# PSUM banks and their ordering for the closing w2 products of a three-layer CIN kernel in raw Bass

A Trainium2 kernel in raw Bass, reviewed for correctness before it was run.

## The reference

~~~python
import numpy as np
import jax
import jax.numpy as jnp
def _softmax(x, axis=-1):
    return jax.nn.softmax(x, axis=axis)
def _gelu(x):
    return jax.nn.gelu(x, approximate=True)
def _silu(x):
    return jax.nn.silu(x)
def _sigmoid(x):
    return jax.nn.sigmoid(x)
def _layernorm(x, axis=-1, eps=1e-05):
    m = jnp.mean(x, axis=axis, keepdims=True)
    v = jnp.var(x, axis=axis, keepdims=True)
    return (x - m) / jnp.sqrt(v + eps)
def _scatter_add(tgt, idx, src, axis=0):
    return tgt.at[idx].add(src)
def _segment_sum(src, seg, n):
    return jax.ops.segment_sum(src, seg, n)
kernel_name = 'mk_rec_standalone_d1_rec_r8_11a73a'
def setup_inputs(seed: int=0):
    np.random.seed(seed)
    _w = jnp.asarray
    def _rec_inputs():
        import jax
        import jax.numpy as jnp
        _rk = jax.random.key(seed)
        r_x = -0.000611745 + 1.00059 * jax.random.normal(jax.random.fold_in(_rk, 1), (512, 39, 16), jnp.float32)
        return r_x
    r_x = _rec_inputs()
    def _L0_rec_setup():
        import jax, jax.numpy as jnp
        import numpy as np
        F0 = 39
        CIN_SIZES = [128, 128, 128]
        B, D = (512, 16)
        def _cin_forward(x, weights, biases):
            x0 = x
            xk = x
            fields = [F0] + CIN_SIZES
            outs = []
            for idx, s in enumerate(CIN_SIZES):
                fk = fields[idx]
                w = weights[idx].reshape(F0, fk, s)
                out = jnp.einsum('bid,bjd,ijs->bsd', x0, xk, w) + biases[idx][None, :, None]
                outs.append(out)
                xk = out
            res = jnp.concatenate(outs[1:], axis=1)
            return jnp.sum(res, axis=-1)
        key = jax.random.key(seed)
        ks = jax.random.split(key, 7)
        fields = [F0] + CIN_SIZES
        inp = {'x': jax.random.normal(ks[0], (B, F0, D), dtype=jnp.float32)}
        for i, s in enumerate(CIN_SIZES):
            m = fields[i] * F0
            inp[f'w{i}'] = jax.random.normal(ks[1 + 2 * i], (m, s), dtype=jnp.float32) * (2.0 / (m + s)) ** 0.5
            inp[f'b{i}'] = jax.random.normal(ks[2 + 2 * i], (s,), dtype=jnp.float32) * 0.02
        return inp
    _L0_rec_all = _L0_rec_setup()
    _L0_rec_in = {k: v for k, v in _L0_rec_all.items() if k in ('w0', 'b0', 'w1', 'b1', 'w2', 'b2')}
    del _L0_rec_all
    return {'r_x': r_x, 'L0_rec_w0': _L0_rec_in['w0'], 'L0_rec_b0': _L0_rec_in['b0'], 'L0_rec_w1': _L0_rec_in['w1'], 'L0_rec_b1': _L0_rec_in['b1'], 'L0_rec_w2': _L0_rec_in['w2'], 'L0_rec_b2': _L0_rec_in['b2']}
def reference(r_x, L0_rec_w0, L0_rec_b0, L0_rec_w1, L0_rec_b1, L0_rec_w2, L0_rec_b2):
    import jax
    import jax.numpy as jnp
    def _L0_rec_ref(x, w0, b0, w1, b1, w2, b2):
        import jax, jax.numpy as jnp
        import numpy as np
        F0 = 39
        CIN_SIZES = [128, 128, 128]
        B, D = (512, 16)
        def _cin_forward(x, weights, biases):
            x0 = x
            xk = x
            fields = [F0] + CIN_SIZES
            outs = []
            for idx, s in enumerate(CIN_SIZES):
                fk = fields[idx]
                w = weights[idx].reshape(F0, fk, s)
                out = jnp.einsum('bid,bjd,ijs->bsd', x0, xk, w) + biases[idx][None, :, None]
                outs.append(out)
                xk = out
            res = jnp.concatenate(outs[1:], axis=1)
            return jnp.sum(res, axis=-1)
        return _cin_forward(x, [w0, w1, w2], [b0, b1, b2])
    y = _L0_rec_ref(r_x, L0_rec_w0, L0_rec_b0, L0_rec_w1, L0_rec_b1, L0_rec_w2, L0_rec_b2)
    return y
_drawn_inputs = setup_inputs
def setup_inputs(seed=0):
    import zlib
    import numpy as np
    out = dict(_drawn_inputs(seed))
    spreads = {}
    factors = {'L0_rec_b0': 3.951}
    for name, (base, spread) in spreads.items():
        noise = np.random.default_rng([zlib.crc32(name.encode()), seed]).standard_normal(out[name].shape)
        drawn = base * np.exp(spread * noise) if base else spread * noise
        out[name] = jnp.asarray(drawn.astype(out[name].dtype))
    for name, factor in factors.items():
        out[name] = (out[name] * factor).astype(out[name].dtype)
    return out
~~~

## The kernel before

This version failed with a data race:

~~~text
PsumBankConflict: PSUM bank conflict (core 0): DVE READ(bankv0) and the earlier PE WRITE(bankv0) both use PSUM bank 0, partitions 0-31, and nothing orders them: the earlier instruction is PE instruction #2448 and engine DVE is only synchronized with PE instructions through #2433. Two engines may not access one 2048-byte PSUM bank within the same 32-partition quadrant at the same time, reads included and whether or not their bytes overlap (here partitions 0-127 on PE and 0-127 on DVE): the bank is one single-ported RAM per partition and the hardware does not arbitrate. On trn2 the NEFF runs to completion and NRT reports TRAINIUM_NC_ERROR_TYPE_PSUM_COLLISION (NRT_EXEC_COMPLETED_WITH_ERR, code 1004), a colliding read can return corrupted data and a colliding Activation or DVE write is mostly dropped; measured for every pairing of a PE write, an Activation read or write and a DVE read or write in one block, clean across quadrants and across banks. Order the two with a semaphore wait, or put them on different banks. (neuron-cc's scheduler fences such pairs, in a pass concourse does not run; Tile serializes the accesses to each PSUM bank.)
Prior Instruction I-5708 :  PE Matmult out=[dt.float32@bankv0_set:[[512, 128], [1, 256]]] in=[dt.float32r@h0h0_set+256:[[512, 128], [1, 256]], dt.float32r@w0l_set+128:[[896, 128], [1, 128]]] start_tensor_calc=False stop_tensor_calc=False tile_size=(128, 128) tile_position=(0, 0)  update:S[g_used]++1
[cut]
~~~

~~~python
import concourse.bass as bass
from concourse import mybir
from contextlib import ExitStack
B, F, D, S = 512, 39, 16, 128
P = 128
N = B * D
NT = N // P
TG = 4
NG = NT // TG
GN = TG * P
BT = P // D
BG = TG * BT
PG = 2
SHIFTS = F // 2 + 1
SC = P // F
NCH = -(-SHIFTS // SC)
ROWS = [F * min(SC, SHIFTS - SC * c) for c in range(NCH)]
R = F * SC
XB = [(0, 4), (4, NCH)]
QI = 4
NQ = -(-F // QI)
WIDE = [min(QI, F - QI * k) for k in range(NQ)]
GQ = TG * NQ
VQ = [1, 3, 6, 8]
SQ = [0, 2, 4, 5, 7, 9]
NV, NS = len(VQ), len(SQ)
VOPS = QI * NV
ACC, SUM, RAW = 0, QI, 2 * QI
BIAS = RAW + WIDE[SQ[-1]]
SLOTS = BIAS + 1
ADDS = NS - 3
FOLD = 3
GC = F + 1
RING = 3
VBODY, SBODY = NV * TG * PG, NS * TG * PG
PAIRS_U, ROUND_U, SPLIT_U, LAYER0_U, SPACE = -3, 0, 3, 8, 4
def chunk_steps(u0):
    return {(u0 + SPACE * c) % GQ: (c, 1 if u0 + SPACE * c >= 0 else 2) for c in range(NCH)}
def early(u0):
    return [c for c in range(NCH) if u0 + SPACE * c < 0]
H0_ROUND_AT, H0_SPLIT_AT = 34, 36
FOLD_AT = [3, 6, 8]
INTO_G_AT = 1
COPY_G_AT = 4
BLOCKS_AT = 3
SUM_AT = [4, 5, 7]
HB = B // 2
HG = NG // 2
W2P = [0, QI, NCH] + list(range(NCH + QI, F, QI)) + [F]
W2N = len(W2P) - 1
W2E = 2
W2S = max(k for k in range(W2N) if S * W2P[k] <= NCH * GN)
W2F = min(k for k in range(W2N) if W2P[k] >= F - W2P[W2S])
GR = 8
LATE = [1, 12]
LATE_COPY = [4, 15]
LATE_FOLD = [1, 3, 5]
W2_ROUND_U = {8: 0, 13: 1, 37: 3, 38: 2}
W2_SPLIT_U = {13: 0, 17: 1}
G_ROUND_U = {0: 0, 1: 1, 4: 2, 5: 3, 12: 4, 16: 5}
G_SPLIT_U = {5: 0, 6: 1, 9: 2, 10: 3, 17: 4, 21: 5}
W2_ROUND_I = {6: 4, 9: 5, 14: 6, 17: 7, 22: 8, 25: 9}
def last_use(index, ring, body):
    bank = index % ring
    same = [j for j in range(index) if j % ring == bank]
    return same[-1] if same else max(j for j in range(body) if j % ring == bank) - body
def build(nc, xt2, xn, w0p, w0q, w1, w2, b0, b1, b2, mask, ident, out):
    f32 = mybir.dt.float32
    f32r = mybir.dt.float32r
    ALU = mybir.AluOpType
    ACT = mybir.ActivationFunctionType
    AX = mybir.AxisListType
    ctx = ExitStack()
    with ctx:
        def sb(name, shape, dt=f32):
            return ctx.enter_context(nc.sbuf_tensor(name, shape, dt))
        def pb(name):
            return ctx.enter_context(nc.psum_tensor(name, [P, 512], f32))
        def sem(name):
            return ctx.enter_context(nc.semaphore(name))
        w0h = sb("w0h", [P, NCH, S], f32r)
        w0l = sb("w0l", [P, NCH, S], f32r)
        wh = sb("wh", [P, F * S], f32r)
        wl = sb("wl", [P, F * S], f32r)
        xa = [sb(f"xa{p}", [R, GN]) for p in range(2)]
        xb = sb("xb", [P, NCH, GN])
        xg = [sb(f"xg{p}", [P, TG, F]) for p in range(2)]
        xs = [sb(f"xs{p}", [P, TG, 2, F]) for p in range(2)]
        zf = [sb(f"zf{p}", [R, GN]) for p in range(2)]
        zh = [sb(f"zh{p}", [P, GN], f32r) for p in range(2)]
        zl = [sb(f"zl{p}", [P, GN], f32r) for p in range(2)]
        h0h = [sb(f"h0h{p}", [P, GN], f32r) for p in range(2)]
        h0l = [sb(f"h0l{p}", [P, GN], f32r) for p in range(2)]
        prod = sb("prod", [P, NS - 1, QI * S])
        slots = [sb(f"slots{p}", [P, SLOTS, S]) for p in range(2)]
        h1 = sb("h1", [P, S])
        h1h = sb("h1h", [P, S], f32r)
        h1l = sb("h1l", [P, S], f32r)
        xblk = [sb(f"xblk{p}", [P, 2, GC, BT], f32r) for p in range(2)]
        gg = [sb(f"gg{p}", [P, GC, BG]) for p in range(2)]
        G = sb("G", [P, NG, GC, BG])
        b0c = sb("b0c", [P, 1])
        b2c = sb("b2c", [P, 1])
        b2d = sb("b2d", [P, 1])
        msk = sb("msk", [P, BT])
        idn = sb("idn", [P, P])
        one = sb("one", [P, 1])
        def staged(rows, g, n):
            return G[0:rows, g:g - (-n // (GC * BG)), :, :].rearrange("p g c b -> p (g c b)")[:, 0:n]
        w0a, w0b, w0f = (staged(R, g, NCH * S).rearrange("p (c s) -> p c s", c=NCH) for g in range(3))
        w1f = staged(P, NG + (-F * S // (GC * BG)), F * S)
        w2f = xb[:, :, :].rearrange("p c n -> p (c n)")
        y1s, y2s = (s[:, :, :].rearrange("p c s -> p (c s)")[:, 0:B] for s in slots)
        osb = prod
        gh = [b[:, n * HB:(n + 1) * HB] for b in (h0h[0], *zh, h0h[1]) for n in range(2)]
        gl = [b[:, n * HB:(n + 1) * HB] for b in (h0l[0], *zl, h0l[1]) for n in range(2)]
        bankv = [pb(f"bankv{n}") for n in range(RING)]
        banks = [pb(f"banks{n}") for n in range(RING)]
        bankh = pb("bankh")
        bankg = pb("bankg")
        s_const = sem("const_loaded")
        s_w0in = sem("w0_loaded")
        s_w1in = [sem(f"w1_loaded{k}") for k in range(0, NQ, 2)]
        s_w2in = [sem(f"w2_loaded{n}") for n in range(2)]
        s_x = [sem(f"x_loaded{p}") for p in range(2)]
        s_xp = [sem(f"x_pairs_loaded{n}") for n in range(len(XB))]
        s_w0 = sem("w0_split")
        s_wh = sem("w_rounded")
        s_wl = sem("w_split")
        s_wv = sem("w2_rounded_by_vector")
        s_b2 = sem("b2_scaled")
        s_z = sem("pairs_made")
        s_zh = sem("pairs_rounded")
        s_zl = sem("pairs_split")
        s_l0 = sem("pairs_used")
        s_h0h = sem("h0_rounded")
        s_h0l = sem("h0_split")
        s_t = sem("quad_ready")
        s_v = sem("products_added")
        s_s = sem("quad_multiplied")
        s_q = sem("products_summed")
        s_f = sem("tile_folded")
        s_xs = sem("x_split")
        s_xk = sem("blocks_ready")
        s_mk = sem("constants_ready")
        s_g = sem("g_ready")
        s_ge = sem("g_copied")
        s_gs = [sem(f"g_stored{p}") for p in range(2)]
        s_gh = sem("g_rounded")
        s_gl = sem("g_split")
        s_gp = sem("g_split_by_gpsimd")
        s_gu = sem("g_used")
        s_yc = sem("y_halves_copied")
        s_yt = sem("y_turned")
        s_yo = sem("y_copied")
        s_out = sem("y_stored")
        block = ctx.enter_context(nc.Block())
        def bodies(eng, body):
            body(0, True, False)
            with eng.Fori(1, NG // PG - 1) as r:
                body(r, False, False)
            body(NG // PG - 1, False, True)
        def turns(r):
            for p in range(PG):
                for q in range(TG):
                    g = r * PG + p
                    yield g, p, q, g * TG + q, p * TG + q
        def columns(k):
            return slice(QI * S * k, QI * S * k + S * WIDE[k])
        def w2_staged(k):
            lo, hi = (S * (i - (k >= W2S) * W2P[W2S]) for i in W2P[k:k + 2])
            return w2f[:, lo:hi]
        def w2_split(k):
            c = slice(S * W2P[k], S * W2P[k + 1])
            if k < W2E:
                return tuple(w[:, :, :].rearrange("p c s -> p (c s)")[:, c] for w in (w0h, w0l))
            return wh[:, c], wl[:, c]
        def last_quad(k):
            return (NT - 1) * NQ + (W2P[k + 1] - 1) // QI + 1
        def half(ap):
            return ap.rearrange("p (g b) -> p g b", b=BG)
        def by_gpsimd(m):
            return m >= F and m % 6 == 0
        def earlier_by_gpsimd(m):
            return sum(by_gpsimd(n) for n in range(m))
        def w1_pair(k):
            return slice(QI * S * k, columns(min(k + 1, NQ - 1)).stop)
        @block.sync
        def _(sp):
            def load_pairs(col, p, n):
                x0 = xt2[0:F, bass.ds(col, GN)]
                lo, hi = XB[n]
                for s in range(SC):
                    if n == 0:
                        sp.dma_start(xa[p][s * F:(s + 1) * F, :], x0).then_inc(s_xp[n], 16)
                    m = min(hi, -(-(SHIFTS - s) // SC)) - lo
                    sp.dma_start(xb[s * F:(s + 1) * F, lo:lo + m, :],
                                 bass.AP(x0.tensor, x0.offset + (s + SC * lo) * N, [[N, F], [SC * N, m], [1, GN]])
                                 ).then_inc(s_xp[n], 16)
            def load_columns(tile, p):
                sp.dma_start(xg[p][:, :, :], xn[:, bass.ds(tile, TG), :]).then_inc(s_x[p], 16)
            load_pairs(0, 0, 0)
            load_pairs(0, 0, 1)
            load_columns(0, 0)
            for n, (lo, hi) in enumerate(XB):
                sp.wait_ge(s_z, hi)
                load_pairs(GN, 1, n)
            load_columns(TG, 1)
            def body(r, first, last):
                for p in range(PG):
                    g = r * PG + p
                    col, tile, before = (v if isinstance(v, int) else sp.snap(v)
                                         for v in ((g + 2) * GN, (g + 1) * TG, g - 1))
                    if not (first and p == 0):
                        if first:
                            sp.wait_ge(s_wl, NQ)
                        sp.wait_ge(s_ge, g * TG)
                        sp.dma_start(G[:, bass.ds(before, 1), :, :], gg[1 - p][:, :, :]).then_inc(s_gs[1 - p], 16)
                        if not (last and p == PG - 1):
                            load_columns(tile, 1 - p)
                    if not last:
                        for n, (lo, hi) in enumerate(XB):
                            sp.wait_ge(s_z, (g + 1) * NCH + hi)
                            load_pairs(col, p, n)
                    elif p == 0:
                        sp.wait_ge(s_z, NG * NCH)
                        sp.dma_start(w2f[:, 0:S * W2P[W2S]], w2[:, 0:S * W2P[W2S]]).then_inc(s_w2in[0], 16)
            bodies(sp, body)
            sp.wait_ge(s_wl, NQ + W2F)
            sp.dma_start(w2f[:, 0:S * (F - W2P[W2S])], w2[:, S * W2P[W2S]:S * F]).then_inc(s_w2in[1], 16)
            sp.wait_ge(s_ge, NT)
            sp.dma_start(G[:, NG - 1:NG, :, :], gg[(NG - 1) % 2][:, :, :]).then_inc(s_gs[(NG - 1) % 2], 16)
            for bt in range(B // P):
                sp.wait_ge(s_yo, bt + 1)
                sp.dma_start(out[bt * P:(bt + 1) * P, :], osb[:, bt, 0:2 * S]).then_inc(s_out, 16)
            sp.wait_ge(s_out, 16 * (B // P))
        @block.scalar
        def _(act):
            act.dma_start(w0a, w0p).then_inc(s_w0in, 16)
            act.dma_start(w0b, w0q).then_inc(s_w0in, 16)
            act.dma_start(b0c[:, :], b0).then_inc(s_const, 16)
            act.dma_start(b2c[:, :], b2).then_inc(s_const, 16)
            for p in range(2):
                act.dma_start(slots[p][:, BIAS, :], b1.partition_broadcast(P)).then_inc(s_const, 16)
            act.dma_start(msk[:, :], mask).then_inc(s_const, 16)
            act.dma_start(idn[:, :], ident).then_inc(s_const, 16)
            for k in range(0, NQ, 2):
                act.dma_start(w1f[:, w1_pair(k)], w1[:, w1_pair(k)]).then_inc(s_w1in[k // 2], 16)
            def round_pairs(g, c, p):
                e = (p + c) % 2
                act.wait_ge(s_z, g * NCH + (c + 1))
                if not (isinstance(g, int) and g == 0 and c < 2):
                    act.wait_ge(s_l0, g * NCH + (c - 1))
                nc.scalar.activation(zh[e][0:ROWS[c], :], zf[e][0:ROWS[c], :], ACT.Copy).then_inc(s_zh, 1)
            def round_h0(g, p):
                act.wait_ge(s_l0, (g + 1) * NCH)
                nc.scalar.activation(h0h[p][:, :], bankh[:, :], ACT.Identity,
                                     bias=b0c[:, 0:1]).then_inc(s_h0h, 1)
            def copy_g(t, ti):
                q, p = ti % TG, ti // TG % 2
                act.wait_ge(s_g, t + 1)
                nc.scalar.activation(gg[p][:, :, q * BT:(q + 1) * BT],
                                     bankg[:, 0:GC * BT].rearrange("p (c b) -> p c b", b=BT),
                                     ACT.Copy).then_inc(s_ge, 1)
            def round_w1(k):
                act.wait_ge(s_w1in[k // 2], 16)
                nc.scalar.activation(wh[:, columns(k)], w1f[:, columns(k)], ACT.Copy).then_inc(s_wh, 1)
            act.wait_ge(s_mk, 3)
            nc.scalar.activation(b2d[:, :], one[:, :], ACT.Identity).then_inc(s_b2, 1)
            act.wait_ge(s_w0, 1)
            nc.scalar.activation(w0h[0:R, :, :], w0f, ACT.Copy).then_inc(s_w0, 1)
            for c in range(NCH):
                round_pairs(0, c, 0)
                if c >= NCH - 3:
                    round_w1(c - (NCH - 3))
            act.wait_ge(s_const, 16 * 6)
            round_h0(0, 0)
            for k in range(3, NQ):
                round_w1(k)
            for c in early(ROUND_U):
                round_pairs(1, c, 1)
            act.wait_ge(s_b2, 1)
            nc.scalar.mul(b2d[:, :], b2c[:, :], float(D)).then_inc(s_b2, 1)
            def round_w2(k):
                if k >= W2E:
                    act.wait_ge(s_t, last_quad(k))
                else:
                    act.wait_ge(s_l0, NG * NCH)
                act.wait_ge(s_w2in[k >= W2S], 16)
                nc.scalar.activation(w2_split(k)[0], w2_staged(k), ACT.Copy).then_inc(s_wh, 1)
            def round_g(m):
                h, i = m // F, m % F
                if i == 0:
                    act.wait_ge(s_gs[0], 16 * (h + 1) * HG // 2)
                    act.wait_ge(s_gs[1], 16 * (h + 1) * HG // 2)
                if m >= GR:
                    act.wait_ge(s_gu, m - GR + 1)
                nc.scalar.activation(half(gh[m % GR]), G[:, h * HG:(h + 1) * HG, i, :],
                                     ACT.Copy).then_inc(s_gh, 1)
            def body(r, first, last):
                for g, p, q, t, ti in turns(r):
                    if q == 0:
                        act.wait_ge(s_x[p], (r + 1) * 16)
                    for k in range(NQ):
                        u = q * NQ + k
                        if k in SQ:
                            n = SQ.index(k)
                            act.wait_ge(s_t, g * GQ + (u + 1))
                            if n == 0 and not (first and ti == 0):
                                act.wait_ge(s_v, t * VOPS + (QI - VOPS))
                            elif n < NS - 1 and not (first and ti == 0):
                                act.wait_ge(s_q, t * ADDS + (max(n - 1, 1) - ADDS))
                            elif n == NS - 1 and not (first and ti < 2):
                                act.wait_ge(s_f, t * FOLD + (1 - 2 * FOLD))
                            bank = banks[(ti * NS + n) % RING]
                            for m in range(WIDE[k]):
                                i = QI * k + m
                                to = prod[:, n, m * S:(m + 1) * S] if n < NS - 1 else slots[ti % 2][:, RAW + m, :]
                                a = nc.scalar.activation(to, bank[:, m * S:(m + 1) * S], ACT.Copy,
                                                         scale=xg[p][:, q, i:i + 1])
                            a.then_inc(s_s, 1)
                        c, ahead = chunk_steps(ROUND_U).get(u, (0, 0))
                        if ahead and not (last and p + ahead >= PG):
                            round_pairs(g + ahead, c, (p + ahead) % 2)
                        if u == H0_ROUND_AT and not (last and p == PG - 1):
                            round_h0(g + 1, 1 - p)
                        if last and p == PG - 1 and W2_ROUND_U.get(u, 1) % 2 == 0:
                            round_w2(W2_ROUND_U[u])
                        if last and p == PG - 1 and u in G_ROUND_U:
                            round_g(G_ROUND_U[u])
                        if k == COPY_G_AT and not (first and ti < 2):
                            if q == 2 and not first:
                                act.wait_ge(s_gs[p], r * 16)
                            copy_g(t - 2, (ti - 2) % (TG * PG))
            bodies(act, body)
            for h in range(2):
                for i in range(F):
                    if h == 0 and W2_ROUND_I.get(i, 1) % 2 == 0:
                        round_w2(W2_ROUND_I[i])
                    if h * F + i not in G_ROUND_U.values():
                        round_g(h * F + i)
                    if h == 0 and i in LATE_COPY:
                        t = NT - 2 + LATE_COPY.index(i)
                        copy_g(t, t % (TG * PG))
                    if h == 1 and i == 4:
                        act.wait_ge(s_b2, 2)
                        act.wait_ge(s_gu, F)
                        act.wait_ge(s_f, NT * FOLD)
                        nc.scalar.activation(half(y1s), G[:, :, F, :], ACT.Copy).then_inc(s_yc, 1)
                        nc.scalar.activation(y2s[:, 0:HB], bankv[0][:, 0:HB], ACT.Identity,
                                             bias=b2d[:, 0:1]).then_inc(s_yc, 1)
            act.wait_ge(s_gu, 2 * F)
            nc.scalar.activation(y2s[:, HB:B], bankv[1][:, 0:HB], ACT.Identity,
                                 bias=b2d[:, 0:1]).then_inc(s_yc, 1)
        @block.vector
        def _(dve):
            def pairs(g, c, p):
                e = (p + c) % 2
                for n, (lo, hi) in enumerate(XB):
                    if c == lo:
                        dve.wait_ge(s_xp[n], (g + 1) * 16 * SC * (2 - n))
                if not (isinstance(g, int) and g == 0 and c < 2):
                    dve.wait_ge(s_zl, g * NCH + (c - 1))
                nc.vector.tensor_tensor(zf[e][0:ROWS[c], :], xa[p][0:ROWS[c], :], xb[0:ROWS[c], c, :],
                                        ALU.mult).then_inc(s_z, 1)
            def split_first(c):
                dve.wait_ge(s_zh, c + 1)
                nc.vector.tensor_tensor(zl[c % 2][0:ROWS[c], :], zf[c % 2][0:ROWS[c], :],
                                        zh[c % 2][0:ROWS[c], :].bitcast(f32), ALU.subtract).then_inc(s_zl, 1)
            def split_h0(g, p):
                dve.wait_ge(s_h0h, g + 1)
                nc.vector.scalar_tensor_tensor(out=h0l[p][:, :], in0=bankh[:, :], scalar=b0c[:, 0:1],
                                               in1=h0h[p][:, :].bitcast(f32), op0=ALU.add,
                                               op1=ALU.subtract).then_inc(s_h0l, 1)
            def fold(t, a, step):
                if step == 0:
                    dve.wait_ge(s_s, (t + 1) * NS)
                    dve.wait_ge(s_q, (t + 1) * ADDS)
                    dve.wait_ge(s_v, (t + 1) * VOPS)
                    if not (isinstance(t, int) and t == 0):
                        dve.wait_ge(s_f, t * FOLD)
                    nc.vector.tensor_reduce(h1[:, :], slots[a][:, :, :].rearrange("p c s -> p s c"),
                                            AX.X, ALU.add).then_inc(s_f, 1)
                elif step == 1:
                    dve.wait_ge(s_f, t * FOLD + 1)
                    if not (isinstance(t, int) and t == 0):
                        dve.wait_ge(s_g, t)
                    nc.vector.tensor_copy(h1h[:, :], h1[:, :]).then_inc(s_f, 1)
                else:
                    dve.wait_ge(s_f, t * FOLD + 2)
                    nc.vector.tensor_tensor(h1l[:, :], h1[:, :], h1h[:, :].bitcast(f32),
                                            ALU.subtract).then_inc(s_f, 1)
            dve.wait_ge(s_w0in, 32)
            nc.vector.tensor_tensor(w0f, w0a, w0b, ALU.add).then_inc(s_w0, 1)
            for c in range(NCH):
                pairs(0, c, 0)
                if c >= 1:
                    split_first(c - 1)
            split_first(NCH - 1)
            for k in range(NQ):
                dve.wait_ge(s_wh, k + 1)
                nc.vector.tensor_tensor(wl[:, columns(k)], w1f[:, columns(k)], wh[:, columns(k)].bitcast(f32),
                                        ALU.subtract).then_inc(s_wl, 1)
                if k == 0:
                    dve.wait_ge(s_const, 16 * 6)
                    split_h0(0, 0)
            for c in early(PAIRS_U):
                pairs(1, c, 1)
            def round_w2(k):
                if k >= W2E:
                    dve.wait_ge(s_t, last_quad(k))
                else:
                    dve.wait_ge(s_l0, NG * NCH)
                dve.wait_ge(s_w2in[k >= W2S], 16)
                nc.vector.tensor_copy(w2_split(k)[0], w2_staged(k)).then_inc(s_wv, 1)
            def split_g(m):
                h, i = m // F, m % F
                dve.wait_ge(s_gh, m + 1)
                nc.vector.tensor_tensor(half(gl[m % GR]), G[:, h * HG:(h + 1) * HG, i, :],
                                        half(gh[m % GR]).bitcast(f32), ALU.subtract).then_inc(s_gl, 1)
            def body(r, first, last):
                for g, p, q, t, ti in turns(r):
                    a = ti % 2
                    if q == 0:
                        dve.wait_ge(s_x[p], (r + 1) * 16)
                    for k in range(NQ):
                        u = q * NQ + k
                        if k in VQ:
                            n = VQ.index(k)
                            dve.wait_ge(s_t, g * GQ + (u + 1))
                            if n == 0:
                                dve.wait_ge(s_s, t * NS + 1)
                            for m in range(QI):
                                i = QI * k + m
                                if n:
                                    dve.wait_ge(s_v, t * VOPS + (QI * (n - 1) + m + 1))
                                part = slots[a][:, ACC + m, :]
                                nc.vector.scalar_tensor_tensor(
                                    out=part, in0=bankv[(ti * NV + n) % RING][:, m * S:(m + 1) * S],
                                    scalar=xg[p][:, q, i:i + 1],
                                    in1=part if n else prod[:, 0, m * S:(m + 1) * S],
                                    op0=ALU.mult, op1=ALU.add).then_inc(s_v, 1)
                        c, ahead = chunk_steps(PAIRS_U).get(u, (0, 0))
                        if ahead and not (last and p + ahead >= PG):
                            pairs(g + ahead, c, (p + ahead) % 2)
                        if u == H0_SPLIT_AT and not (last and p == PG - 1):
                            split_h0(g + 1, 1 - p)
                        if last and p == PG - 1 and W2_ROUND_U.get(u, 0) % 2:
                            round_w2(W2_ROUND_U[u])
                        if last and p == PG - 1 and u in G_SPLIT_U:
                            split_g(G_SPLIT_U[u])
                        if k in FOLD_AT and not (first and ti == 0):
                            fold(t - 1, 1 - a, FOLD_AT.index(k))
            bodies(dve, body)
            for h in range(2):
                for i in range(F):
                    m = h * F + i
                    if h == 0 and W2_ROUND_I.get(i, 0) % 2:
                        round_w2(W2_ROUND_I[i])
                    if m not in G_SPLIT_U.values() and not by_gpsimd(m):
                        split_g(m)
                    if h == 0 and i in LATE_FOLD:
                        fold(NT - 1, (NT - 1) % 2, LATE_FOLD.index(i))
            for bt in range(B // P):
                dve.wait_ge(s_yt, bt + 1)
                nc.vector.tensor_copy(osb[:, bt, 0:2 * S], banks[bt % 2][:, 0:2 * S]).then_inc(s_yo, 1)
        @block.gpsimd
        def _(pool):
            for p in range(2):
                nc.gpsimd.memset(xblk[p][:, :, :, :].bitcast(f32), 0.0).then_inc(s_mk, 1)
            nc.gpsimd.memset(one[:, :], 1.0).then_inc(s_mk, 1)
            pool.wait_ge(s_w0, 2)
            nc.gpsimd.tensor_tensor(w0l[0:R, :, :], w0f, w0h[0:R, :, :].bitcast(f32), ALU.subtract).then_inc(s_w0, 1)
            pool.wait_ge(s_mk, 3)
            pool.wait_ge(s_const, 16 * 6)
            for p in range(2):
                nc.gpsimd.tensor_copy(xblk[p][:, 0, F, :], msk[:, :]).then_inc(s_mk, 1)
            def split_pairs(g, c, p):
                e = (p + c) % 2
                pool.wait_ge(s_zh, g * NCH + (c + 1))
                nc.gpsimd.tensor_tensor(zl[e][0:ROWS[c], :], zf[e][0:ROWS[c], :],
                                        zh[e][0:ROWS[c], :].bitcast(f32), ALU.subtract).then_inc(s_zl, 1)
            for c in early(SPLIT_U):
                split_pairs(1, c, 1)
            def split_w2(k):
                if k % 2:
                    pool.wait_ge(s_wv, k // 2 + 1)
                else:
                    pool.wait_ge(s_wh, NQ + k // 2 + 1)
                rounded, rest = w2_split(k)
                nc.gpsimd.tensor_tensor(rest, w2_staged(k), rounded.bitcast(f32), ALU.subtract).then_inc(s_wl, 1)
            def body(r, first, last):
                for g, p, q, t, ti in turns(r):
                    a = ti % 2
                    sums = slots[a][:, SUM:SUM + QI, :].rearrange("p c s -> p (c s)")
                    if q == 0:
                        pool.wait_ge(s_x[p], (r + 1) * 16)
                        nc.gpsimd.tensor_tensor(xs[p][:, :, 0, :].bitcast(f32r), xg[p][:, :, :],
                                                one[:, :].unsqueeze(2).broadcast_to([P, TG, F]),
                                                ALU.mult).then_inc(s_xs, 1)
                        pool.wait_ge(s_xs, 2 * g + 1)
                        nc.gpsimd.tensor_tensor(xs[p][:, :, 1, :], xg[p][:, :, :], xs[p][:, :, 0, :],
                                                ALU.subtract).then_inc(s_xs, 1)
                        pool.wait_ge(s_xs, 2 * g + 2)
                    for k in range(NQ):
                        u = q * NQ + k
                        if k in SUM_AT:
                            n = SUM_AT.index(k) + 2
                            pool.wait_ge(s_s, t * NS + (n + 1))
                            if n == 2:
                                if not (first and ti < 2):
                                    pool.wait_ge(s_f, t * FOLD + (1 - 2 * FOLD))
                                nc.gpsimd.tensor_tensor(sums, prod[:, 1, :], prod[:, 2, :],
                                                        ALU.add).then_inc(s_q, 1)
                            else:
                                pool.wait_ge(s_q, t * ADDS + (n - 2))
                                nc.gpsimd.tensor_tensor(sums, sums, prod[:, n, :], ALU.add).then_inc(s_q, 1)
                        c, ahead = chunk_steps(SPLIT_U).get(u, (0, 0))
                        if ahead and not (last and p + ahead >= PG):
                            split_pairs(g + ahead, c, (p + ahead) % 2)
                        if last and p == PG - 1 and u in W2_SPLIT_U:
                            split_w2(W2_SPLIT_U[u])
                        if k == BLOCKS_AT:
                            if first and ti < 2:
                                pool.wait_ge(s_mk, 5)
                            else:
                                pool.wait_ge(s_g, t - 1)
                            nc.gpsimd.tensor_tensor(
                                xblk[a][:, :, 0:F, :], xs[p][:, q, :, :].unsqueeze(3).broadcast_to([P, 2, F, BT]),
                                msk[:, :].unsqueeze(1).unsqueeze(1).broadcast_to([P, 2, F, BT]),
                                ALU.mult).then_inc(s_xk, 1)
            bodies(pool, body)
            for k in range(W2N):
                if k not in W2_SPLIT_U.values():
                    split_w2(k)
            for m in range(F, 2 * F):
                if by_gpsimd(m):
                    pool.wait_ge(s_gh, m + 1)
                    nc.gpsimd.tensor_tensor(half(gl[m % GR]), G[:, HG:NG, m - F, :],
                                            half(gh[m % GR]).bitcast(f32), ALU.subtract).then_inc(s_gp, 1)
        @block.tensor
        def _(pe):
            def product(o, ah, al, bh, bl, start=True, stop=True):
                nc.tensor.matmul(o, ah, bh, start=start, stop=False)
                nc.tensor.matmul(o, ah, bl, start=False, stop=False)
                return nc.tensor.matmul(o, al, bh, start=False, stop=stop)
            def layer0(g, c, p):
                n, e = ROWS[c], (p + c) % 2
                pe.wait_ge(s_zl, g * NCH + (c + 1))
                product(bankh[:, :], w0h[0:n, c, :], w0l[0:n, c, :], zh[e][0:n, :], zl[e][0:n, :],
                        start=(c == 0), stop=(c == NCH - 1)).then_inc(s_l0, 1)
            def into_g(t, a):
                pe.wait_ge(s_f, (t + 1) * FOLD)
                pe.wait_ge(s_xk, t + 1)
                if not (isinstance(t, int) and t == 0):
                    pe.wait_ge(s_ge, t)
                product(bankg[:, 0:GC * BT], h1h[:, :], h1l[:, :],
                        xblk[a][:, 0, :, :].rearrange("p c b -> p (c b)"),
                        xblk[a][:, 1, :, :].rearrange("p c b -> p (c b)")).then_inc(s_g, 1)
            pe.wait_ge(s_w0, 3)
            for c in range(NCH):
                layer0(0, c, 0)
            def body(r, first, last):
                for g, p, q, t, ti in turns(r):
                    for k in range(NQ):
                        u = q * NQ + k
                        if u == 0:
                            pe.wait_ge(s_h0l, g + 1)
                        if first and ti == 0:
                            pe.wait_ge(s_wl, k + 1)
                        if k in VQ:
                            index = ti * NV + VQ.index(k)
                            before = last_use(index, RING, VBODY)
                            if not (first and before < 0):
                                pe.wait_ge(s_v, t * VOPS + QI * (before + 1 - ti * NV))
                            bank = bankv[index % RING]
                        else:
                            index = ti * NS + SQ.index(k)
                            before = last_use(index, RING, SBODY)
                            if not (first and before < 0):
                                pe.wait_ge(s_s, t * NS + (before + 1 - ti * NS))
                            bank = banks[index % RING]
                        columns_q = slice(q * P, (q + 1) * P)
                        product(bank[:, 0:S * WIDE[k]], h0h[p][:, columns_q], h0l[p][:, columns_q],
                                wh[:, columns(k)], wl[:, columns(k)]).then_inc(s_t, 1)
                        c, ahead = chunk_steps(LAYER0_U).get(u, (0, 0))
                        if ahead and not (last and p + ahead >= PG):
                            if c == 0:
                                pe.wait_ge(s_h0l, g + 1)
                            layer0(g + ahead, c, (p + ahead) % 2)
                        if k == INTO_G_AT and not (first and ti < 2):
                            into_g(t - 2, ti % 2)
            bodies(pe, body)
            for h in range(2):
                for i in range(F):
                    m = h * F + i
                    part = sum(i >= start for start in W2P) - 1
                    if h == 0 and i == W2P[part]:
                        pe.wait_ge(s_wl, NQ + part + 1)
                    if by_gpsimd(m):
                        pe.wait_ge(s_gp, earlier_by_gpsimd(m) + 1)
                    else:
                        pe.wait_ge(s_gl, m - earlier_by_gpsimd(m) + 1)
                    rounded, rest = (w[:, (i - W2P[part]) * S:(i - W2P[part] + 1) * S] for w in w2_split(part))
                    product(bankv[h][:, 0:HB], rounded, rest,
                            gh[m % GR], gl[m % GR], start=(i == 0), stop=(i == F - 1)).then_inc(s_gu, 1)
                    if h == 0 and i in LATE:
                        t = NT - 2 + LATE.index(i)
                        into_g(t, t % 2)
            for bt in range(B // P):
                if bt == 0:
                    pe.wait_ge(s_yc, 2)
                if bt * P == HB:
                    pe.wait_ge(s_yc, 3)
                if bt >= 2:
                    pe.wait_ge(s_yo, bt - 1)
                nc.tensor.transpose(banks[bt % 2][:, 0:S], y1s[:, bt * P:(bt + 1) * P], idn[:, :])
                nc.tensor.transpose(banks[bt % 2][:, S:2 * S], y2s[:, bt * P:(bt + 1) * P],
                                    idn[:, :]).then_inc(s_yt, 1)
def kernel(r_x, L0_rec_w0, L0_rec_b0, L0_rec_w1, L0_rec_b1, L0_rec_w2, L0_rec_b2):
    import numpy as np
    import concourse.bacc as bacc
    from concourse.bass_utils import run_bass_kernel_spmd
    x = np.asarray(r_x)
    xt = x.transpose(1, 0, 2).reshape(F, N)
    w0 = np.asarray(L0_rec_w0).reshape(F, F, S)
    w0p = np.zeros((R, NCH, S), w0.dtype)
    w0q = np.zeros((R, NCH, S), w0.dtype)
    i = np.arange(F)
    for k in range(SHIFTS):
        c, r = divmod(k, SC)
        w0p[r * F:(r + 1) * F, c] = w0[i, (i + k) % F]
        if k:
            w0q[r * F:(r + 1) * F, c] = w0[(i + k) % F, i]
    arrays = {
        "xt2": np.concatenate([xt, xt[:SC * NCH]], axis=0),
        "xn": x.reshape(NT, BT, F, D).transpose(1, 3, 0, 2).reshape(P, NT, F),
        "w0p": w0p,
        "w0q": w0q,
        "w1": np.asarray(L0_rec_w1).reshape(F, S, S).transpose(1, 0, 2).reshape(S, F * S),
        "w2": np.asarray(L0_rec_w2).reshape(F, S, S).transpose(1, 0, 2).reshape(S, F * S),
        "b0": np.asarray(L0_rec_b0).reshape(S, 1),
        "b1": np.asarray(L0_rec_b1).reshape(S),
        "b2": np.asarray(L0_rec_b2).reshape(S, 1),
        "mask": np.kron(np.eye(BT, dtype=np.float32), np.ones((D, 1), np.float32)),
        "ident": np.eye(P, dtype=np.float32),
    }
    nc = bacc.Bacc("TRN2", target_bir_lowering=False, num_devices=1)
    ins, args = {}, []
    for name, a in arrays.items():
        ins[f"in_{name}"] = np.ascontiguousarray(a)
        args.append(nc.dram_tensor(f"in_{name}", a.shape, mybir.dt.from_np(a.dtype), kind="ExternalInput").ap())
    args.append(nc.dram_tensor("out_y", (B, 2 * S), mybir.dt.float32, kind="ExternalOutput").ap())
    build(nc, *args)
    r = run_bass_kernel_spmd(nc, [ins], core_ids=[0])
    return r.results[0]["out_y"]
~~~

## The change

The closing phase multiplies the 39 rounded-and-split w2 blocks with G, one half of the batch at a time, and accumulates each half in a PSUM bank borrowed from the ring that held the layer-1 products for the vector engine. The change continues the ring where the body stops: `banky` names the banks that indices `VBODY` and `VBODY + 1` would take. Before each half the tensor engine waits on `s_v` until the vector engine has finished the last body read of that bank. The scalar engine evacuates both halves from the same `banky` list.

~~~diff
--- before.py
+++ after.py
@@ -115,8 +115,9 @@
         gh = [b[:, n * HB:(n + 1) * HB] for b in (h0h[0], *zh, h0h[1]) for n in range(2)]
         gl = [b[:, n * HB:(n + 1) * HB] for b in (h0l[0], *zl, h0l[1]) for n in range(2)]
         bankv = [pb(f"bankv{n}") for n in range(RING)]
         banks = [pb(f"banks{n}") for n in range(RING)]
+        banky = [bankv[(VBODY + h) % RING] for h in range(2)]
         bankh = pb("bankh")
         bankg = pb("bankg")
         s_const = sem("const_loaded")
         s_w0in = sem("w0_loaded")
@@ -346,12 +347,12 @@
                         act.wait_ge(s_b2, 2)
                         act.wait_ge(s_gu, F)
                         act.wait_ge(s_f, NT * FOLD)
                         nc.scalar.activation(half(y1s), G[:, :, F, :], ACT.Copy).then_inc(s_yc, 1)
-                        nc.scalar.activation(y2s[:, 0:HB], bankv[0][:, 0:HB], ACT.Identity,
+                        nc.scalar.activation(y2s[:, 0:HB], banky[0][:, 0:HB], ACT.Identity,
                                              bias=b2d[:, 0:1]).then_inc(s_yc, 1)
             act.wait_ge(s_gu, 2 * F)
-            nc.scalar.activation(y2s[:, HB:B], bankv[1][:, 0:HB], ACT.Identity,
+            nc.scalar.activation(y2s[:, HB:B], banky[1][:, 0:HB], ACT.Identity,
                                  bias=b2d[:, 0:1]).then_inc(s_yc, 1)
         @block.vector
         def _(dve):
             def pairs(g, c, p):
@@ -591,8 +592,9 @@
                         if k == INTO_G_AT and not (first and ti < 2):
                             into_g(t - 2, ti % 2)
             bodies(pe, body)
             for h in range(2):
+                pe.wait_ge(s_v, NT * VOPS + QI * (last_use(h + VBODY, RING, VBODY) + 1 - VBODY))
                 for i in range(F):
                     m = h * F + i
                     part = sum(i >= start for start in W2P) - 1
                     if h == 0 and i == W2P[part]:
@@ -601,9 +603,9 @@
                         pe.wait_ge(s_gp, earlier_by_gpsimd(m) + 1)
                     else:
                         pe.wait_ge(s_gl, m - earlier_by_gpsimd(m) + 1)
                     rounded, rest = (w[:, (i - W2P[part]) * S:(i - W2P[part] + 1) * S] for w in w2_split(part))
-                    product(bankv[h][:, 0:HB], rounded, rest,
+                    product(banky[h][:, 0:HB], rounded, rest,
                             gh[m % GR], gl[m % GR], start=(i == 0), stop=(i == F - 1)).then_inc(s_gu, 1)
                     if h == 0 and i in LATE:
                         t = NT - 2 + LATE.index(i)
                         into_g(t, t % 2)
~~~

## The check

The check is the build for the chip, then a run in the instruction-level simulator with its race detector on. The run must end, and the outputs must be finite and agree with the reference within bounds. The ways it can end:

A. it passes
B. a data race: two accesses to the same memory (SBUF, PSUM or DRAM) that nothing orders, a PSUM bank conflict among them
C. a semaphore race: a wait that different increments can meet, or an increment or clear that is not ordered with a wait and can change what the wait sees
D. deadlock or hang: instructions wait on each other for ever, whether the build finds the cycle, the simulator stops, or the run times out
E. NaN or inf turns up in an output or on the way
F. wrong values: finite, but they differ from the reference by more than the check allows
G. a read of memory that was never written or still holds another tile's data, or an access out of bounds
H. the build refuses the kernel: no space, an operand or instruction that the hardware rules do not allow, or a check of the builder such as low-precision accumulation
I. the chip stops the program with an error

## The review, before the run

**Banks of the closing products.** `VBODY` is 32 and `RING` is 3, so `banky` is `[bankv[2], bankv[0]]`.
- In the last body trip, index 29 is the final user of `bankv[2]`, 30 of `bankv[0]` and 31 of `bankv[1]`.
- For h=0, `last_use(32, 3, 32)` is 29, so the wait is 1024 + 4·(30−32) = 1016. Tile 63 starts at 63·16 = 1008 and index 29 is its second vector quad, so its four reads end at 1016.
- For h=1, `last_use(33, 3, 32)` is 30 and the wait is 1020, the end of the third quad.
- Both waits are exact. Only DVE increments `s_v`, once per read, so no other increment can meet them. This closes the reported pair, the DVE read of index 30 against the closing PE write.

**Evacuation.** ACT reads `banky[0]` after `act.wait_ge(s_gu, F)`, when all 39 products of h=0 are complete. PE is then writing `bankv[0]`, a different bank. `banky[1]` is read after `s_gu >= 2 * F`. All three uses were renamed consistently. `into_g` inside h=0 writes `bankg`, so its `start` does not clear the open group's bits.

**Deadlock from the new wait.** DVE reaches 1016 at k=3 of tile 63. Before that it needs `s_t`, which the body already produces, and `s_gh` for m=0..5. Those roundings have m < `GR` and so no `s_gu` wait.
- `into_g(62)` needs fold 62 and copy 61, both in tile 63.
- `into_g(63)` after i=12 needs the DVE folds at i=1,3,5 and the ACT copy at i=4.
- ACT's copy 63 at i=15 follows `round_g(15)`, which needs only `s_gu >= 8`. No cycle appears.

**w2 staging.** W2P = 0,4,7,11,…,35,39; W2S=7, W2F=4.
- The first load waits for `s_z` = 112, so `xb` is no longer read.
- The second load covers columns 0..1535 and waits for `s_wl >= 14`. Splits 0..3 have then read columns 0..1919, and each split follows its rounding.
- `w0h` is overwritten after `s_l0` = 112. `wh` blocks are overwritten after `last_quad(k)`, for example 633 for k=2 (i=7..10) and 634 for k=3.
- Parts are split in order 0..9, matching PE's `NQ + part + 1`. DVE's ten `s_wl` increments precede the Pool ones through PE, `s_l0` and the roundings.

**G rings.** `gh[0:2]` lies in `h0h[0]`, free once ACT has seen `s_t` = 601. `gh[2:6]` lies in `zh`, free after `s_l0` = 112. `gh[6:8]` lies in `h0h[1]`, free after ACT's final `s_t` wait of 640. Later reuse waits for `s_gu >= m - GR + 1`, and DVE and Pool inherit it through `s_gh`. PE's `s_gl` and `s_gp` counts agree with the `by_gpsimd` split (42, 48, …, 72).

**G completeness.** At h=1 ACT waits for 128 on both `s_gs`, eight stores each. The last store follows `s_ge` = 64, which is reached during h=0.

**Output.** `y1s` and `y2s` reuse `slots` after `s_f` = 192. `osb` reuses `prod` after fold 63 waited for `s_q` and `s_s`. Transposes follow `s_yc`, and reuse of `banks` follows `s_yo`. Four output stores match `s_out` = 64.

**Shapes and initialisation.** HB is 256 fp32 columns, inside one bank. Every stationary and moving tile is written on all 128 partitions before the closing products read it.

**Numerics.** Three products per hi/lo pair, bias D·b2 and mask column F for y1 match the reference. `start=(i == 0)` begins each half, and the PSUM page's first-matmul rule in the Trainium skill is kept.

**Least trust.** The code after the earlier failure point deserves the least, chiefly the reuse of `wh` and `w2f` across the second w2 load. The failing run stopped before it, so only this reading covers it. The counts above close it.

Chances: A 0.90, B 0.04, C 0.01, D 0.01, E 0.005, F 0.02, G 0.005, H 0.005, I 0.005.

Forecast: A

## The result

The version passed the check.

## Why

**The earlier failure names the pair.** The printed PE instruction reads `h0h0_set+256` and `w0l_set+128` and updates `g_used`. That is the third matmul of closing product m=1: `gh[1]` is the second half of `h0h[0]`, and block i=1 of w2 part 0 starts at column 128 of `w0l`.

The gap from #2433 to #2448 is 15 PE instructions. Three matmuls each for quads k=7, 8 and 9 of tile 63 give nine, and products m=0 and m=1 give six. So DVE had last seen quad k=6, whose `s_t` count is 637. That quad is index 30, which sits in `bankv[0]`. The old code wrote its first half into that same bank.

**Why nothing ordered it before.** The waits in front of m=0 and m=1 were on `s_wl` and `s_gl`. `G_SPLIT_U` places splits 0 and 1 at u=5 and u=6, three tiles before tile 63, and `W2_SPLIT_U` places w2 split 0 at u=13, in tile 61, so those waits say nothing about tile 63. PE's latest `s_v` wait in the body, at k=8, is 1008 + 4 = 1012, the end of index 28. The first later wait that reaches past index 30 is in `into_g(62)`, after i=1: it waits for `s_f` = 189, and that increment comes on DVE behind index 31.

**What orders it now.** The closing code follows the ring: `banky = [bankv[(VBODY + h) % RING] for h in range(2)]` gives `bankv[2]`, then `bankv[0]`. The added line is `pe.wait_ge(s_v, NT * VOPS + QI * (last_use(h + VBODY, RING, VBODY) + 1 - VBODY))`.
- For h=0, `last_use` is 29 and the wait is 1024 − 8 = 1016, the fourth read of index 29.
- For h=1, `last_use` is 30 and the wait is 1020, the fourth read of index 30.

DVE alone increments `s_v`, once per read.

**The rename alone would not suffice.** PE would know only 1012 when it first wrote `bankv[2]`, and index 29 ends at 1016. The wait supplies the order; the bank choice lets it stop one quad sooner. Keeping `bankv[0]` with a wait of 1020 should also order that half. Neither variant was run.

**Small slips nearby (not run).** Passing `h` instead of `h + VBODY` to `last_use` gives −2 for h=0, so the wait becomes 892, long met. Leaving ACT on `bankv[0][:, 0:HB]` would make it read a bank that PE is filling for h=1, with `s_gu >= F` as its latest wait on PE's products. That would give a conflict or the wrong half.

**No cycle from the wait.** On PE the wait follows the whole body. DVE reaches 1016 at u=33 of the last group. Before that it needs body work of the other engines, the first w2 load (for `round_w2(1)` at u=13) and roundings m=0 to 5, none of which waits on `s_gu`. The run ended, as this predicts.

**Evacuation and reuse.** ACT reads `banky[0]` after `act.wait_ge(s_gu, F)` while PE writes another bank. The second w2 load waits for `s_wl` = 14, when splits 0 to 3 have read past its 1536 columns.

**What stays unsettled.** The pass covers this input. The h=1 wait looks redundant, because product m=6 already needs an `s_gl` increment that DVE issues after its body. No printed run tests leaving out that wait alone.

## On a chip

The simulator pass leaves open whether all engines keep pace on silicon: the Trainium skill's VectorE page warns of a trn2 deadlock under dense completion increments from several engines, and this kernel increments semaphores densely from every compute engine. How the chip rounds the `f32r` copies that the hi/lo split relies on is shown by nothing here. No chip run is printed.

## The review in hindsight

The forecast was right. The deciding step was to turn `banky` and the wait into numbers: indices 29 and 30 as last users, 1016 and 1020 as their ends, then "Only DVE increments `s_v`, once per read". That closed the reported pair by arithmetic, and the naming of index 30 agrees with the 15-instruction gap in the tool message.

The deadlock check was also sound. It named `s_t` and the roundings that DVE needs before 1016 and found no `s_gu` wait among them; the first w2 load, which DVE also needs for `round_w2(1)` at u=13 and which that list leaves out, does not wait on `s_gu` either.

One thing was left undone: the review did not explain why the race opened at all. The early `G_SPLIT_U` slots let PE pass its `s_gl` waits before DVE had finished tile 63. That would have shown the first two closing products as the exposed window, and the new wait as the essential part of the change. It does not affect the verdict.

## What to carry to other kernels

When an epilogue borrows PSUM banks from a ring, treat its first write as the next ring index and wait for the last reader of that bank, with the count worked out in numbers. Waits on an epilogue's input data do not stand in for this when that data was prepared early, inside the loop. Choosing another bank of the ring may just move the conflict to another reader, so check that a wait covers that reader too; the Trainium skill's PSUM page asks for ordering by bank and quadrant, reads included.
